# Moving the whole weight high/low split onto the Vector engine with two counting semaphores, and shortening the look-ahead for groups and weight chunks

A Trainium2 kernel in raw Bass, reviewed for correctness before it was run.

## The reference

~~~python
import numpy as np
import jax
import jax.numpy as jnp
def _softmax(x, axis=-1):
    return jax.nn.softmax(x, axis=axis)
def _gelu(x):
    return jax.nn.gelu(x, approximate=True)
def _silu(x):
    return jax.nn.silu(x)
def _sigmoid(x):
    return jax.nn.sigmoid(x)
def _layernorm(x, axis=-1, eps=1e-5):
    m = jnp.mean(x, axis=axis, keepdims=True)
    v = jnp.var(x, axis=axis, keepdims=True)
    return (x - m) / jnp.sqrt(v + eps)
def _scatter_add(tgt, idx, src, axis=0):
    return tgt.at[idx].add(src)
def _segment_sum(src, seg, n):
    return jax.ops.segment_sum(src, seg, n)
kernel_name = 'mk_rec_standalone_d1_rec_724ae1'
def setup_inputs(seed: int = 0):
    np.random.seed(seed)
    _w = jnp.asarray
    def _rec_inputs():
        import jax
        import jax.numpy as jnp
        _rk = jax.random.key(seed)
        r_feature_emb = 7.22013e-05 + 1.00017 * jax.random.normal(jax.random.fold_in(_rk, 1), (4096, 32, 64), jnp.float32)
        return r_feature_emb
    r_feature_emb = _rec_inputs()
    def _L0_rec_setup():
        import jax, jax.numpy as jnp
        import numpy as np
        from itertools import combinations
        NUM_FIELDS = 32
        EMBED = 64
        PAIRS = np.array(list(combinations(range(NUM_FIELDS), 2)), dtype=np.int32)
        key = jax.random.key(seed)
        k1, k2 = jax.random.split(key)
        feature_emb = jax.random.normal(k1, (4096, NUM_FIELDS, EMBED), dtype=jnp.float32)
        W = jax.random.normal(k2, (PAIRS.shape[0], EMBED, EMBED), dtype=jnp.float32) * (1.0 / np.sqrt(EMBED))
        return {'feature_emb': feature_emb, 'W': W}
    _L0_rec_all = _L0_rec_setup()
    _L0_rec_in = {k: v for k, v in _L0_rec_all.items() if k in ('W', )}
    del _L0_rec_all
    return {
        "r_feature_emb": r_feature_emb,
        "L0_rec_W": _L0_rec_in["W"],
    }
def reference(r_feature_emb, L0_rec_W):
    import jax
    import jax.numpy as jnp
    def _L0_rec_ref(feature_emb, W):
        import jax, jax.numpy as jnp
        import numpy as np
        from itertools import combinations
        NUM_FIELDS = 32
        EMBED = 64
        PAIRS = np.array(list(combinations(range(NUM_FIELDS), 2)), dtype=np.int32)
        idx_i = jnp.asarray(PAIRS[:, 0])
        idx_j = jnp.asarray(PAIRS[:, 1])
        v_i = feature_emb[:, idx_i, :]
        v_j = feature_emb[:, idx_j, :]
        proj = jnp.einsum('bpe,pfe->bpf', v_i, W)
        return proj * v_j
    y = _L0_rec_ref(r_feature_emb, L0_rec_W)
    return y
_drawn_inputs = setup_inputs
def setup_inputs(seed=0):
    import zlib
    import numpy as np
    out = dict(_drawn_inputs(seed))
    spreads = {}
    factors = {}
    for name, (base, spread) in spreads.items():
        noise = np.random.default_rng([zlib.crc32(name.encode()), seed]).standard_normal(out[name].shape)
        drawn = base * np.exp(spread * noise) if base else spread * noise
        out[name] = jnp.asarray(drawn.astype(out[name].dtype))
    for name, factor in factors.items():
        out[name] = (out[name] * factor).astype(out[name].dtype)
    return out
~~~

## The kernel before

This version passed the check below.

~~~python
from contextlib import ExitStack
import concourse.bass as bass
from concourse import mybir
F32 = mybir.dt.float32
F32R = mybir.dt.float32r
MULT = mybir.AluOpType.mult
SUBTRACT = mybir.AluOpType.subtract
NOT_EQUAL = mybir.AluOpType.not_equal
COPY = mybir.ActivationFunctionType.Copy
P = 128
BATCH, FIELDS, EMBED = 4096, 32, 64
TILES = BATCH // P
PAIRS = FIELDS * (FIELDS - 1) // 2
COLS = PAIRS * EMBED
BANK = 512
HALF = 512
CHUNK = 2 * HALF
CHUNKS = COLS // CHUNK
UNIT_PAIRS = 24
UNIT_COLS = UNIT_PAIRS * EMBED
PSUM_SLOTS = 2
STAGES = 5
RAW_SLOTS = 5
GROUPS = FIELDS // 2
TURN_SLOTS = 2
XT_SLOTS = 4
AHEAD_GROUP = 2
AHEAD_W = 3
CHUNKS_AT_ONCE = 2
SPLIT_LOWER_AT = 20
SPLIT_UPPER_AT = 1
def first_pair(i):
    return i * (FIELDS - 1) - i * (i - 1) // 2
def plan():
    units = []
    for i in range(FIELDS - 1):
        pairs = FIELDS - 1 - i
        if pairs > UNIT_PAIRS:
            first = (pairs + 1) // 2
            units += [[(i, i + 1, first)], [(i, i + 1 + first, pairs - first)]]
        elif sum(p[2] for p in units[-1]) + pairs <= UNIT_PAIRS and pairs < UNIT_PAIRS // 2 + 1:
            units[-1].append((i, i + 1, pairs))
        else:
            units.append([(i, i + 1, pairs)])
    start = [first_pair(u[0][0]) + u[0][1] - u[0][0] - 1 for u in units] + [PAIRS]
    return [(u, s * EMBED, (e - s) * EMBED) for u, s, e in zip(units, start, start[1:])]
UNITS = plan()
N = len(UNITS)
assert N % PSUM_SLOTS == 0 and N % STAGES == 0 and GROUPS % XT_SLOTS == 0
ROUNDS = N // STAGES
FIRST_UNIT_OF_GROUP = [min(u for u in range(N) for p in UNITS[u][0] if p[0] // 2 == g)
                       for g in range(GROUPS)]
LAST_UNIT_OF_GROUP = [max(u for u in range(N) for p in UNITS[u][0] if p[0] // 2 == g)
                      for g in range(GROUPS)]
FIRST_UNIT_OF_CHUNK = [max(u for u in range(N) if UNITS[u][1] <= k * CHUNK) for k in range(CHUNKS)]
LAST_CHUNK_OF_UNIT = [(UNITS[u][1] + UNITS[u][2] - 1) // CHUNK for u in range(N)]
def groups_asked_at(u):
    ahead, v = divmod(u + AHEAD_GROUP, N)
    return [(ahead, g) for g in range(GROUPS) if FIRST_UNIT_OF_GROUP[g] == v]
assert SPLIT_LOWER_AT >= FIRST_UNIT_OF_GROUP[GROUPS // 2 - 1] - AHEAD_GROUP
def groups_asked_before():
    return [g for g in range(GROUPS) if FIRST_UNIT_OF_GROUP[g] < AHEAD_GROUP]
def chunks_asked_at(u):
    return [k for k in range(CHUNKS_AT_ONCE, CHUNKS) if max(FIRST_UNIT_OF_CHUNK[k] - AHEAD_W, 0) == u]
def group_fields(g):
    return [i for i in (2 * g, 2 * g + 1) if i < FIELDS - 1]
def matmul_pieces(unit, start):
    pieces, col = [], 0
    for i, _, pairs in unit:
        end, stretches = col + pairs * EMBED, []
        while col < end:
            n = min(end, (col // BANK + 1) * BANK) - col
            stretches.append((col, start + col, n))
            col += n
        pieces.append((i, stretches))
    return pieces
def build(nc, x, wt, out):
    with ExitStack() as ctx:
        def sbuf(name, shape, dtype=F32):
            return ctx.enter_context(nc.sbuf_tensor(name, shape, dtype))
        def psum(name, cols):
            return ctx.enter_context(nc.psum_tensor(name, [P, cols], F32))
        def sem(name):
            return ctx.enter_context(nc.semaphore(name))
        w = sbuf("w", [P, COLS], F32R)
        w_raw = sbuf("w_raw", [P, RAW_SLOTS, HALF])
        x_rows = sbuf("x_rows", [P, 2, FIELDS * EMBED])
        x_parts = sbuf("x_parts", [P, FIELDS, 2, EMBED], F32R)
        x_turned = sbuf("x_turned", [P, XT_SLOTS, 2, 2, P], F32R)
        stage = sbuf("stage", [P, STAGES, UNIT_COLS])
        identity = sbuf("identity", [P, P])
        products = [psum(f"products{s}", UNIT_COLS) for s in range(PSUM_SLOTS)]
        turned = [psum(f"turned{s}", BANK)[:, 0:2 * P].rearrange("p (i b) -> p i b", i=2)
                  for s in range(TURN_SLOTS)]
        x_group0_landed = sem("x_group0_landed")
        x_landed = [sem(f"x_landed{s}") for s in range(2)]
        w_landed = [sem(f"w_landed{s}") for s in range(RAW_SLOTS)]
        identity_zeroed = sem("identity_zeroed")
        identity_ready = sem("identity_ready")
        w_high0_ready = sem("w_high0_ready")
        w_high1_ready = sem("w_high1_ready")
        w_low0_ready = sem("w_low0_ready")
        w_low1_ready = sem("w_low1_ready")
        x_high_ready = sem("x_high_ready")
        x_low_ready = sem("x_low_ready")
        group_turned = sem("group_turned")
        group_ready = sem("group_ready")
        unit_multiplied = sem("unit_multiplied")
        unit_done = sem("unit_done")
        stored = [sem(f"stored{s}") for s in range(STAGES)]
        block = ctx.enter_context(nc.Block())
        def over_tiles(engine, step):
            step(0, 0, True, False)
            with engine.Fori(0, (TILES - 2) // 2) as n:
                step(2 * n + 1, 1, False, False)
                step(2 * n + 2, 0, False, False)
            step(TILES - 1, 1, False, True)
        def x_landings(t, buffer):
            return (t - buffer) * 8 + 16
        lower, upper = slice(0, EMBED), slice(EMBED, P)
        def w_cols(k, half):
            return slice(k * CHUNK + half * HALF, k * CHUNK + (half + 1) * HALF)
        def wait_for_w(engine, k):
            engine.wait_ge(w_low0_ready, k + 1)
            engine.wait_ge(w_low1_ready, k + 1)
            engine.wait_ge(w_high1_ready, 2 * (k + 1))
        def splits(t, half):
            return 2 * t + half + 2
        def fields_of(half):
            return half * FIELDS // 2, (half + 1) * FIELDS // 2
        @block.sync
        def _(sp):
            def load_x(t, buffer):
                sp.dma_start(x_rows[:, buffer, :], x[bass.ds(t * P, P), :]).then_inc(x_landed[buffer], 16)
            def load_w(k):
                if k >= RAW_SLOTS:
                    wait_for_w(sp, k - RAW_SLOTS)
                sp.dma_start(w_raw[:, k % RAW_SLOTS, :], wt[:, k * HALF:(k + 1) * HALF]) \
                    .then_inc(w_landed[k % RAW_SLOTS], 16)
            def tile(t, buffer, first, last):
                for u, (_, start, cols) in enumerate(UNITS):
                    if first:
                        for k in chunks_loaded_at(u):
                            load_w(k)
                    sp.wait_ge(unit_done, t * N + u + 1)
                    sp.dma_start(out[bass.ds(t * P, P), start:start + cols], stage[:, u % STAGES, 0:cols]) \
                        .then_inc(stored[u % STAGES], 16)
                    if u == 0 and not last:
                        load_x(t + 1, 1 - buffer)
            def chunks_loaded_at(u):
                ks = chunks_asked_at(u)
                return [k + RAW_SLOTS for k in (ks if u else [*range(CHUNKS_AT_ONCE), *ks])
                        if k + RAW_SLOTS < CHUNKS]
            sp.dma_start(x_rows[:, 0, 0:2 * EMBED], x[0:P, 0:2 * EMBED]).then_inc(x_group0_landed, 16)
            load_w(0)
            sp.dma_start(x_rows[:, 0, 2 * EMBED:], x[0:P, 2 * EMBED:]).then_inc(x_landed[0], 16)
            for k in range(1, RAW_SLOTS):
                load_w(k)
            over_tiles(sp, tile)
            for s in range(STAGES):
                sp.wait_ge(stored[s], 16 * ROUNDS * TILES)
        @block.gpsimd
        def _(pool):
            nc.gpsimd.memset(identity[:, :], 0.0).then_inc(identity_zeroed, 1)
            pool.wait_ge(identity_zeroed, 1)
            nc.gpsimd.affine_select(out=identity[:, :], in_=identity[:, :], compare_op=NOT_EQUAL, fill=1.0,
                                    base=0, pattern=[[-1, P]], channel_multiplier=1).then_inc(identity_ready, 1)
            def split_low(buffer, a, b, highs):
                pool.wait_ge(x_high_ready, highs)
                nc.gpsimd.tensor_tensor(
                    x_parts[:, a:b, 1, :].bitcast(F32),
                    x_rows[:, buffer, a * EMBED:b * EMBED].rearrange("p (i e) -> p i e", e=EMBED),
                    x_parts[:, a:b, 0, :].bitcast(F32), SUBTRACT).then_inc(x_low_ready, 1)
            def split_w_low(k):
                pool.wait_ge(w_high1_ready, 2 * k + 1)
                nc.gpsimd.tensor_tensor(w[upper, w_cols(k, 1)], w_raw[upper, k % RAW_SLOTS, :],
                                        w[upper, w_cols(k, 1)].bitcast(F32), SUBTRACT).then_inc(w_low1_ready, 1)
            def split_w_lows(chunks, splits_before):
                if chunks:
                    pool.wait_ge(x_low_ready, splits_before)
                    for k in chunks:
                        split_w_low(k)
                    pool.wait_ge(w_low1_ready, chunks[-1] + 1)
            def tile(t, buffer, first, last):
                for u in range(N):
                    if first:
                        split_w_lows(chunks_asked_at(u), splits(0, u > SPLIT_UPPER_AT) + (u > SPLIT_LOWER_AT))
                    if u == SPLIT_UPPER_AT:
                        split_low(buffer, *fields_of(1), splits(t, 1))
                    if u == SPLIT_LOWER_AT and not last:
                        split_low(1 - buffer, *fields_of(0), splits(t + 1, 0))
            split_low(0, 0, 2, 1)
            split_w_lows([0], 1)
            split_low(0, 2, FIELDS // 2, splits(0, 0))
            split_w_lows([*range(1, CHUNKS_AT_ONCE)], splits(0, 0))
            over_tiles(pool, tile)
        @block.scalar
        def _(act):
            def split_high(buffer, a, b):
                nc.scalar.activation(
                    x_parts[:, a:b, 0, :],
                    x_rows[:, buffer, a * EMBED:b * EMBED].rearrange("p (i e) -> p i e", e=EMBED),
                    COPY).then_inc(x_high_ready, 1)
            def split_high_half(t, buffer, half, first):
                act.wait_ge(x_landed[buffer], x_landings(t, buffer))
                if not first:
                    act.wait_ge(group_turned, (t - 1) * GROUPS + (half + 1) * GROUPS // 2)
                split_high(buffer, *fields_of(half))
            def evacuate(t, g, first):
                act.wait_ge(group_turned, t * GROUPS + g + 1)
                if not first:
                    behind, before = divmod(g - XT_SLOTS, GROUPS)
                    act.wait_ge(unit_multiplied, (t + behind) * N + LAST_UNIT_OF_GROUP[before] + 1)
                n = len(group_fields(g))
                for rows, swapped, source in ((slice(0, P), 0, slice(0, P)), (lower, 1, upper), (upper, 1, lower)):
                    nc.scalar.activation(x_turned[rows, g % XT_SLOTS, swapped, 0:n, :],
                                         turned[g % TURN_SLOTS][source, 0:n, :], COPY) \
                        .then_inc(group_ready, 1)
            def round_w(k):
                act.wait_ge(w_landed[k % RAW_SLOTS], 16 * (k // RAW_SLOTS + 1))
                raw = w_raw[:, k % RAW_SLOTS, :]
                nc.scalar.activation(w[lower, w_cols(k, 0)], raw[lower, :], COPY).then_inc(w_high0_ready, 1)
                nc.scalar.activation(w[upper, w_cols(k, 1)], raw[upper, :], COPY).then_inc(w_high1_ready, 1)
                nc.scalar.activation(w[lower, w_cols(k, 1)], raw[upper, :], COPY).then_inc(w_high1_ready, 1)
            def tile(t, buffer, first, last):
                for u in range(N):
                    for ahead, g in groups_asked_at(u):
                        if not (last and ahead):
                            evacuate(t + ahead, g, first and not ahead and g < XT_SLOTS)
                    if first:
                        for k in chunks_asked_at(u):
                            round_w(k)
                    if u == SPLIT_UPPER_AT:
                        split_high_half(t, buffer, 1, first)
                    if u == SPLIT_LOWER_AT and not last:
                        split_high_half(t + 1, 1 - buffer, 0, False)
            act.wait_ge(x_group0_landed, 16)
            split_high(0, 0, 2)
            round_w(0)
            for g in groups_asked_before():
                evacuate(0, g, True)
            act.wait_ge(x_landed[0], x_landings(0, 0))
            split_high(0, 2, FIELDS // 2)
            for k in range(1, CHUNKS_AT_ONCE):
                round_w(k)
            over_tiles(act, tile)
        @block.tensor
        def _(pe):
            def transpose(t, g, first):
                if first and g == 0:
                    pe.wait_ge(x_low_ready, 1)
                elif g in (0, GROUPS // 2) or first and g == 1:
                    pe.wait_ge(x_low_ready, splits(t, g // (GROUPS // 2)))
                if not first or g >= TURN_SLOTS:
                    pe.wait_ge(group_ready, 3 * (t * GROUPS + g - TURN_SLOTS + 1))
                for n, i in enumerate(group_fields(g)):
                    parts = x_parts[:, i, :, :].bitcast(F32).rearrange("p s e -> p (s e)")
                    last = nc.tensor.transpose(turned[g % TURN_SLOTS][:, n, :], parts, identity[:, :])
                last.then_inc(group_turned, 1)
            def multiply(t, u, first):
                unit, start, _ = UNITS[u]
                for g in range(GROUPS):
                    if FIRST_UNIT_OF_GROUP[g] == u:
                        pe.wait_ge(group_ready, 3 * (t * GROUPS + g + 1))
                if first:
                    wait_for_w(pe, LAST_CHUNK_OF_UNIT[u])
                if not first or u >= PSUM_SLOTS:
                    pe.wait_ge(unit_done, t * N + u - PSUM_SLOTS + 1)
                slot = products[u % PSUM_SLOTS]
                for i, stretches in matmul_pieces(unit, start):
                    for swapped in range(2):
                        weights = x_turned[:, i // 2 % XT_SLOTS, swapped, i % 2, :]
                        for c, wc, n in stretches:
                            last = nc.tensor.matmul(slot[:, c:c + n], weights, w[:, wc:wc + n],
                                                    start=(swapped == 0), stop=(swapped == 1))
                last.then_inc(unit_multiplied, 1)
            def tile(t, buffer, first, last):
                for u in range(N):
                    for ahead, g in groups_asked_at(u):
                        if not (last and ahead):
                            transpose(t + ahead, g, first and not ahead)
                    multiply(t, u, first)
            pe.wait_ge(identity_ready, 1)
            for g in groups_asked_before():
                transpose(0, g, True)
            over_tiles(pe, tile)
        @block.vector
        def _(dve):
            def split_w_low(k):
                dve.wait_ge(w_high0_ready, k + 1)
                nc.vector.tensor_tensor(w[upper, w_cols(k, 0)], w_raw[lower, k % RAW_SLOTS, :],
                                        w[lower, w_cols(k, 0)].bitcast(F32), SUBTRACT).then_inc(w_low0_ready, 1)
            def tile(t, buffer, first, last):
                if first:
                    for k in range(CHUNKS_AT_ONCE):
                        split_w_low(k)
                    dve.wait_ge(x_group0_landed, 16)
                dve.wait_ge(x_landed[buffer], x_landings(t, buffer))
                for u, (unit, _, _) in enumerate(UNITS):
                    if first:
                        for k in chunks_asked_at(u):
                            split_w_low(k)
                    dve.wait_ge(unit_multiplied, t * N + u + 1)
                    if not first or u >= STAGES:
                        dve.wait_ge(stored[u % STAGES], (t * ROUNDS + u // STAGES) * 16)
                    col = 0
                    for _, j, pairs in unit:
                        n = pairs * EMBED
                        done = nc.vector.tensor_tensor(stage[:, u % STAGES, col:col + n],
                                                       products[u % PSUM_SLOTS][:, col:col + n],
                                                       x_rows[:, buffer, j * EMBED:j * EMBED + n], MULT)
                        col += n
                    done.then_inc(unit_done, 1)
            over_tiles(dve, tile)
def kernel(r_feature_emb, L0_rec_W):
    import numpy as np
    import concourse.bacc as bacc
    from concourse.bass_utils import run_bass_kernel_spmd
    x = np.ascontiguousarray(r_feature_emb).reshape(BATCH, FIELDS * EMBED)
    w = np.asarray(L0_rec_W).reshape(CHUNKS, 2, HALF, EMBED)
    wt = np.ascontiguousarray(w.transpose(1, 3, 0, 2)).reshape(P, COLS // 2)
    nc = bacc.Bacc("TRN2", target_bir_lowering=False, num_devices=1)
    x_dram = nc.dram_tensor("x", x.shape, F32, kind="ExternalInput").ap()
    wt_dram = nc.dram_tensor("wt", wt.shape, F32, kind="ExternalInput").ap()
    out_dram = nc.dram_tensor("out", (BATCH, COLS), F32, kind="ExternalOutput").ap()
    build(nc, x_dram, wt_dram, out_dram)
    result = run_bass_kernel_spmd(nc, [{"x": x, "wt": wt}], core_ids=[0])
    return result.results[0]["out"].reshape(BATCH, PAIRS, EMBED)
~~~

## The change

The kernel keeps each weight as a rounded high part plus a remainder, stacked on the two partition halves of `w`. This version lets the Scalar engine round each half of a chunk in the rows where it landed, and lets the Vector engine write the remainder into the opposite rows. GpSimd is freed of weight work, and four weight semaphores become two. The distances at which field groups and weight chunks are prepared ahead of their units drop to one and two units.

~~~diff
--- before.py
+++ after.py
@@ -23,10 +23,10 @@
 RAW_SLOTS = 5
 GROUPS = FIELDS // 2
 TURN_SLOTS = 2
 XT_SLOTS = 4
-AHEAD_GROUP = 2
-AHEAD_W = 3
+AHEAD_GROUP = 1
+AHEAD_W = 2
 CHUNKS_AT_ONCE = 2
 SPLIT_LOWER_AT = 20
 SPLIT_UPPER_AT = 1
 def first_pair(i):
@@ -96,12 +96,10 @@
         x_landed = [sem(f"x_landed{s}") for s in range(2)]
         w_landed = [sem(f"w_landed{s}") for s in range(RAW_SLOTS)]
         identity_zeroed = sem("identity_zeroed")
         identity_ready = sem("identity_ready")
-        w_high0_ready = sem("w_high0_ready")
-        w_high1_ready = sem("w_high1_ready")
-        w_low0_ready = sem("w_low0_ready")
-        w_low1_ready = sem("w_low1_ready")
+        w_high_ready = sem("w_high_ready")
+        w_low_ready = sem("w_low_ready")
         x_high_ready = sem("x_high_ready")
         x_low_ready = sem("x_low_ready")
         group_turned = sem("group_turned")
         group_ready = sem("group_ready")
@@ -116,15 +114,8 @@
                 step(2 * n + 2, 0, False, False)
             step(TILES - 1, 1, False, True)
         def x_landings(t, buffer):
             return (t - buffer) * 8 + 16
-        lower, upper = slice(0, EMBED), slice(EMBED, P)
-        def w_cols(k, half):
-            return slice(k * CHUNK + half * HALF, k * CHUNK + (half + 1) * HALF)
-        def wait_for_w(engine, k):
-            engine.wait_ge(w_low0_ready, k + 1)
-            engine.wait_ge(w_low1_ready, k + 1)
-            engine.wait_ge(w_high1_ready, 2 * (k + 1))
         def splits(t, half):
             return 2 * t + half + 2
         def fields_of(half):
             return half * FIELDS // 2, (half + 1) * FIELDS // 2
@@ -133,9 +124,9 @@
             def load_x(t, buffer):
                 sp.dma_start(x_rows[:, buffer, :], x[bass.ds(t * P, P), :]).then_inc(x_landed[buffer], 16)
             def load_w(k):
                 if k >= RAW_SLOTS:
-                    wait_for_w(sp, k - RAW_SLOTS)
+                    sp.wait_ge(w_low_ready, k - RAW_SLOTS + 1)
                 sp.dma_start(w_raw[:, k % RAW_SLOTS, :], wt[:, k * HALF:(k + 1) * HALF]) \
                     .then_inc(w_landed[k % RAW_SLOTS], 16)
             def tile(t, buffer, first, last):
                 for u, (_, start, cols) in enumerate(UNITS):
@@ -170,30 +161,14 @@
                 nc.gpsimd.tensor_tensor(
                     x_parts[:, a:b, 1, :].bitcast(F32),
                     x_rows[:, buffer, a * EMBED:b * EMBED].rearrange("p (i e) -> p i e", e=EMBED),
                     x_parts[:, a:b, 0, :].bitcast(F32), SUBTRACT).then_inc(x_low_ready, 1)
-            def split_w_low(k):
-                pool.wait_ge(w_high1_ready, 2 * k + 1)
-                nc.gpsimd.tensor_tensor(w[upper, w_cols(k, 1)], w_raw[upper, k % RAW_SLOTS, :],
-                                        w[upper, w_cols(k, 1)].bitcast(F32), SUBTRACT).then_inc(w_low1_ready, 1)
-            def split_w_lows(chunks, splits_before):
-                if chunks:
-                    pool.wait_ge(x_low_ready, splits_before)
-                    for k in chunks:
-                        split_w_low(k)
-                    pool.wait_ge(w_low1_ready, chunks[-1] + 1)
-            def tile(t, buffer, first, last):
-                for u in range(N):
-                    if first:
-                        split_w_lows(chunks_asked_at(u), splits(0, u > SPLIT_UPPER_AT) + (u > SPLIT_LOWER_AT))
-                    if u == SPLIT_UPPER_AT:
-                        split_low(buffer, *fields_of(1), splits(t, 1))
-                    if u == SPLIT_LOWER_AT and not last:
-                        split_low(1 - buffer, *fields_of(0), splits(t + 1, 0))
+            def tile(t, buffer, first, last):
+                split_low(buffer, *fields_of(1), splits(t, 1))
+                if not last:
+                    split_low(1 - buffer, *fields_of(0), splits(t + 1, 0))
             split_low(0, 0, 2, 1)
-            split_w_lows([0], 1)
             split_low(0, 2, FIELDS // 2, splits(0, 0))
-            split_w_lows([*range(1, CHUNKS_AT_ONCE)], splits(0, 0))
             over_tiles(pool, tile)
         @block.scalar
         def _(act):
             def split_high(buffer, a, b):
@@ -211,18 +186,20 @@
                 if not first:
                     behind, before = divmod(g - XT_SLOTS, GROUPS)
                     act.wait_ge(unit_multiplied, (t + behind) * N + LAST_UNIT_OF_GROUP[before] + 1)
                 n = len(group_fields(g))
-                for rows, swapped, source in ((slice(0, P), 0, slice(0, P)), (lower, 1, upper), (upper, 1, lower)):
+                high, low = slice(0, EMBED), slice(EMBED, P)
+                for rows, swapped, source in ((slice(0, P), 0, slice(0, P)), (high, 1, low), (low, 1, high)):
                     nc.scalar.activation(x_turned[rows, g % XT_SLOTS, swapped, 0:n, :],
                                          turned[g % TURN_SLOTS][source, 0:n, :], COPY) \
                         .then_inc(group_ready, 1)
             def round_w(k):
                 act.wait_ge(w_landed[k % RAW_SLOTS], 16 * (k // RAW_SLOTS + 1))
-                raw = w_raw[:, k % RAW_SLOTS, :]
-                nc.scalar.activation(w[lower, w_cols(k, 0)], raw[lower, :], COPY).then_inc(w_high0_ready, 1)
-                nc.scalar.activation(w[upper, w_cols(k, 1)], raw[upper, :], COPY).then_inc(w_high1_ready, 1)
-                nc.scalar.activation(w[lower, w_cols(k, 1)], raw[upper, :], COPY).then_inc(w_high1_ready, 1)
+                for half in range(2):
+                    rows = slice(half * EMBED, (half + 1) * EMBED)
+                    c = k * CHUNK + half * HALF
+                    nc.scalar.activation(w[rows, c:c + HALF], w_raw[rows, k % RAW_SLOTS, :], COPY) \
+                        .then_inc(w_high_ready, 1)
             def tile(t, buffer, first, last):
                 for u in range(N):
                     for ahead, g in groups_asked_at(u):
                         if not (last and ahead):
@@ -262,9 +239,9 @@
                 for g in range(GROUPS):
                     if FIRST_UNIT_OF_GROUP[g] == u:
                         pe.wait_ge(group_ready, 3 * (t * GROUPS + g + 1))
                 if first:
-                    wait_for_w(pe, LAST_CHUNK_OF_UNIT[u])
+                    pe.wait_ge(w_low_ready, LAST_CHUNK_OF_UNIT[u] + 1)
                 if not first or u >= PSUM_SLOTS:
                     pe.wait_ge(unit_done, t * N + u - PSUM_SLOTS + 1)
                 slot = products[u % PSUM_SLOTS]
                 for i, stretches in matmul_pieces(unit, start):
@@ -286,11 +263,16 @@
             over_tiles(pe, tile)
         @block.vector
         def _(dve):
             def split_w_low(k):
-                dve.wait_ge(w_high0_ready, k + 1)
-                nc.vector.tensor_tensor(w[upper, w_cols(k, 0)], w_raw[lower, k % RAW_SLOTS, :],
-                                        w[lower, w_cols(k, 0)].bitcast(F32), SUBTRACT).then_inc(w_low0_ready, 1)
+                for half in range(2):
+                    rows = slice(half * EMBED, (half + 1) * EMBED)
+                    across = slice((1 - half) * EMBED, (2 - half) * EMBED)
+                    c = k * CHUNK + half * HALF
+                    dve.wait_ge(w_high_ready, 2 * k + half + 1)
+                    last = nc.vector.tensor_tensor(w[across, c:c + HALF], w_raw[rows, k % RAW_SLOTS, :],
+                                                   w[rows, c:c + HALF].bitcast(F32), SUBTRACT)
+                last.then_inc(w_low_ready, 1)
             def tile(t, buffer, first, last):
                 if first:
                     for k in range(CHUNKS_AT_ONCE):
                         split_w_low(k)
~~~

## The check

The check is the build for the chip, then a run in the instruction-level simulator with its race detector on. The run must end, and the outputs must be finite and agree with the reference within bounds. The ways it can end:

A. it passes
B. a data race: two accesses to the same memory (SBUF, PSUM or DRAM) that nothing orders, a PSUM bank conflict among them
C. a semaphore race: a wait that different increments can meet, or an increment or clear that is not ordered with a wait and can change what the wait sees
D. deadlock or hang: instructions wait on each other for ever, whether the build finds the cycle, the simulator stops, or the run times out
E. NaN or inf turns up in an output or on the way
F. wrong values: finite, but they differ from the reference by more than the check allows
G. a read of memory that was never written or still holds another tile's data, or an access out of bounds
H. the build refuses the kernel: no space, an operand or instruction that the hardware rules do not allow, or a check of the builder such as low-precision accumulation
I. the chip stops the program with an error

## The review, before the run

**Layout of `w`.** `round_w` writes high(half 0) to rows 0–63 and high(half 1) to rows 64–127. `split_w_low` writes each remainder to the `across` rows. Half-0 columns hold high over low, and half-1 columns hold low over high. The two matmuls use x as (high, low) and as (low, high), so their sum is (xh+xl)·(w_lower+w_upper) in either stacking. A stretch that crosses a half boundary is therefore also right. Every row of every column is written: 31 chunks × 2 halves × 2 row sets.

**`w` ordering.** ACT raises `w_high_ready` twice per chunk, and DVE waits for `2 * k + half + 1`. DVE raises `w_low_ready` once per chunk, on the half-1 instruction. The half-0 write rests on in-order DVE completion, as `unit_done` already did for units of several pieces. PE waits for `LAST_CHUNK_OF_UNIT[u] + 1`. Through DVE's own waits this also covers ACT's writes.

**`w_raw` reuse.** The load of chunk k waits for `w_low_ready >= k-4`. That implies both DVE reads of chunk k-5 are done, and both ACT reads through `w_high_ready`. `w_landed` has one DMA in flight per slot, so no wait can be met by the wrong one.

**Units and look-ahead.** `plan()` gives N = 30. First units of groups 0–15 are 0, 4, 8, 12, 15, 17, 19, 21, 23, 25, 26, 27, 28, 29, 29, 29. The assertion becomes 20 >= 21-1, an equality that holds. At u=20 ACT evacuates group 7 before the lower split waits for `group_turned` of t·16+8.

**Tightest place for deadlock, u=28.** PE transposes groups 13, 14 and 15 and then multiplies unit 28.
- Evacuating group 15 reuses the slot of group 11, whose last unit is 28, so ACT waits for `unit_multiplied` of tN+29.
- PE's transpose of group 15 needs only group 13 evacuated, and that needs unit 26. Group 14 needs unit 27.
- Multiply(28) needs group 12, evacuated at u=27, and in the first tile chunk 30. Chunk 30 is rounded and split at u=26.
- At u=29 the next tile's group 0 needs group 14 evacuated, and its slot needs unit 28. Multiply(29) then needs group 15, which unit 28 released.

No cycle is left.

**Chunk look-ahead in the first tile.** Chunk 2 is asked at u=0, 3 at 1, 9 at 7, 10 at 9, 14 and 15 at 13, 18 and 19 at 16, 29 and 30 at 26. Units 9, 15, 18, 25 and 28 end in chunks 9, 15, 19, 26 and 30, asked at 7, 13, 16, 23 and 26. DVE has therefore always split a unit's chunks before it waits for that unit. SP loads chunk k when chunk k-5 is asked, at an earlier unit; chunk 7 loads at u=0 and is needed at u=5. SP's wait there is met by DVE before DVE needs that iteration's store.

**GpSimd splits.** `x_high_ready` and `x_low_ready` count 1, 2, then 2t+3 and 2t+4, matching `splits`. Overwriting `x_parts` is guarded by ACT's `group_turned` wait before each high split, and GpSimd waits on `x_high_ready`. The dropped same-engine waits protected only the in-place weight split, which is gone. `x_rows` refill still follows `unit_done` of the next tile, after all three readers.

**PSUM.** 2×3 product banks plus two transpose banks make eight. Reuse is guarded by `unit_done` and `group_ready`, unchanged.

**Operand rules.** In both DVE halves the two SBUF inputs start on the same partition (0 or 64), so the Vector engine rule on inputs in different quadrants is not touched. The output starts 64 partitions away, a form the earlier half-0 split already used. The output stays F32R, as the matmul expects.

**Names and space.** No use of `lower`, `upper`, `w_cols` or `wait_for_w` remains. SBUF is unchanged at 209,408 bytes per partition, below the roughly 208 KiB (212,992 bytes) that the Trainium skill's SBUF page calls usable.

**Numerics.** The same four partial products are formed; only the row placement differs.

The least trusted place is the group 13–15 sequence around units 28 and 29, where ACT and PE wait on each other most closely.

Chances: A 93%, B 2%, C 1%, D 2%, E 0.3%, F 0.7%, G 0.3%, H 0.6%, I 0.1%.

Forecast: A

## The result

The version passed the check.

## Why

The pass shows only that no fault was detected. The lines below explain why the code gave no reason to expect one. Every slip named here is reasoning about a variant that was not run.

**Stacking of `w`.** `round_w` writes high parts to `w[rows, c:c + HALF]`, and `split_w_low` writes remainders to `w[across, c:c + HALF]`. Half 0 holds high over low, and half 1 holds low over high. `x_turned` supplies (high, low) for `swapped` 0 and (low, high) for `swapped` 1. Their sum has all four partial products in either stacking. If `across` were replaced by `rows`, the opposite 64 rows would never be written, and the matmul would read memory that the simulator fills with NaN.

**Semaphore counts.** ACT raises `w_high_ready` twice per chunk. DVE waits for `2 * k + half + 1`, so each half waits for its own rounding. DVE raises `w_low_ready` once per chunk, and PE waits for `LAST_CHUNK_OF_UNIT[u] + 1`. Moving `last.then_inc(w_low_ready, 1)` into the half loop would double the count. PE could then start before its last chunks were split, and SP could refill a raw slot too early.

**Half-0 writes.** The half-0 subtraction has no increment of its own. The increment on the half-1 instruction stands for both, through the Vector engine's in-order completion. The version before used the same idea for `unit_done` on units with several pieces, and it passed.

**Raw slots.** SP reloads a slot behind `sp.wait_ge(w_low_ready, k - RAW_SLOTS + 1)`. DVE's read comes after ACT's, because DVE first waited on `w_high_ready`. One wait therefore covers both readers.

**ACT against PE at the end of a tile.** With `AHEAD_GROUP = 1`, groups 13, 14 and 15 are all requested at u=28.
- In ACT's code the evacuation of group 15 comes at u=28 and reuses the slot of group 11, whose last unit is 28. ACT waits there for PE's multiply(28).
- In PE's code the transposes of groups 13 to 15 come before multiply(28). The last of them needs only group 13 evacuated, which needs unit 26.
- multiply(28) needs group 12, which ACT evacuated at u=27. In the first tile it also needs chunk 30, which `AHEAD_W = 2` has ACT round at u=26.

A weight look-ahead of 0 would have broken this. `round_w(30)` would sit at u=28, behind the evacuation of group 15. ACT would wait for multiply(28), PE would wait for chunk 30 through DVE, and DVE would wait for ACT.

**The lower split.** The assertion becomes 20 >= 21 - 1, an equality. `AHEAD_GROUP = 0` with the same `SPLIT_LOWER_AT` would fail it before any build.

**GpSimd.** With the weight work gone, the first two x splits follow each other with only `x_high_ready` waits between. PE's `pe.wait_ge(x_low_ready, 1)` for group 0 is still met by the first split: ACT raises `x_high_ready` to 2 after evacuating group 0, which follows that wait. No such chain stands between the second split and the third, so PE's wait for `splits(0, 0)`, which is 2, at group 1 relies on GpSimd completing them in order. The version before relied on the same order between a tile's upper split and the next tile's lower split after the first tile. Each split's `x_high_ready` target follows ACT's order, and the check reported no semaphore race.

**Not settled.** Nothing shown says whether the change is faster, or how close the values came to the bound. A smaller `AHEAD_W` was not run.

## On a chip

A simulator pass leaves open whether the half-0 remainder has fully landed when the half-1 increment fires; the code rests on in-order completion there. The Trainium skill's page "VectorE: DVE Perf Modes" warns that back-to-back Vector instructions do not make a write visible to the next one's read, but it does not measure this write-then-signal case. Nothing shown gives the chip's float32r rounding in the ScalarE copies or the resulting error.

## The review in hindsight

The forecast was right. The step that decided it was working out `plan()` to N = 30 with the first unit of each group and the last units that slot reuse turns on, then tracing ACT and PE at u=28 and u=29 against the new look-ahead. That showed the waits traced there to be met by something earlier in the other engine's code. The chunk table did the same for `AHEAD_W = 2`, including chunk 30 at u=26 before the evacuation that waits for multiply(28).

One sentence was looser than the code allows: "The dropped same-engine waits protected only the in-place weight split, which is gone." `pool.wait_ge(x_low_ready, splits_before)` also happened to separate the second x split from the third, since `split_w_lows([*range(1, CHUNKS_AT_ONCE)], splits(0, 0))` stood between them. After the change the two follow each other with only an `x_high_ready` wait between, both raise `x_low_ready`, and PE's wait for 2 at group 1 must be met by the second. The code leaves this to in-order completion on GpSimd, and the review gave no line or reason for it.

## What to carry to other kernels

When several semaphores are merged into one counter, recompute every wait from increments per item, and check that the last increment stands for all earlier writes of that item. When a look-ahead distance is shortened, list what each engine does in code order at the tightest units and follow each wait to its holder, including one-time work such as weight preparation queued behind those waits. When work leaves an engine, check what the removed waits also separated, not only what they were placed for.
